# A change to a kernel

A Trainium2 kernel in raw Bass. Each change is traced through the code before it is run; then its result is given, and at the end why.

## The inputs

From the reference program:

~~~python
kernel_name = 'mk_xattn_seq_d2_seqx_r8_d2d27d'
~~~

The reference program's inputs, by name, type and shape:

~~~text
x: float32 [4, 256, 256]
ctx_2048: float32 [4, 512, 256]
mask_BxS2_bf1: bool [4, 512]
L0_xattn_ln1_w: float32 [256]
L0_xattn_ln1_b: float32 [256]
L0_xattn_q_w: float32 [256, 256]
L0_xattn_q_b: float32 [256]
L0_xattn_k_w: float32 [256, 256]
L0_xattn_k_b: float32 [256]
L0_xattn_v_w: float32 [256, 256]
L0_xattn_v_b: float32 [256]
L0_xattn_cproj_w: float32 [256, 256]
L0_xattn_cproj_b: float32 [256]
L0_xattn_ln2_w: float32 [256]
L0_xattn_ln2_b: float32 [256]
L0_xattn_fc_w: float32 [256, 1024]
L0_xattn_fc_b: float32 [1024]
L0_xattn_proj_w: float32 [1024, 256]
L0_xattn_proj_b: float32 [256]
L1_xattn_w_q: float32 [256, 256]
L1_xattn_w_k: float32 [256, 256]
L1_xattn_w_v: float32 [256, 256]
L1_xattn_w_o: float32 [256, 256]
L1_xattn_alpha: float32 []
~~~

## The kernel

This version passes the check below. Parts that the changes do not touch are left out, as marked.

~~~python
from contextlib import ExitStack
import concourse.bass as bass
from concourse import mybir
F32 = mybir.dt.float32
F32R = mybir.dt.float32r
BF16 = mybir.dt.bfloat16
U8 = mybir.dt.uint8
ACT = mybir.ActivationFunctionType
ALU = mybir.AluOpType
AX = mybir.AxisListType
P = 128
B, LQ, D = 4, 256, 256
LK = 512
H, HD = 16, 16
# ... lines 15 to 18 left out
DC = D // P
# ... lines 20 to 24 left out
HC = P // HD
SLOTS = 8
VW = HD + 1
TERMS_Q = (0, 0, 1, 0, 1, 2)
TERMS_K = (0, 1, 0, 2, 1, 0)
ROW_MASK = len(TERMS_Q) * HD
ROW_MAX = ROW_MASK + 1
ROWS = ROW_MAX + 3 * GH
MASKED = 2.0 ** 126
Q_SCALE = HD ** -0.5
L1_SCALE = D ** -0.5
NS = NG * SLOTS
START = 7
U_CT, U_ZT, U_Q, U_K, U_V, PRE_USES = 0, 2, 3, 4, 6, 8
FIRST_ORDER = (U_CT, U_CT + 1, U_ZT, U_K, U_Q, U_K + 1, U_V, U_V + 1)
LN1_AT = 7
PRE_AT = {7: 0, 8: 1, 9: 2, 10: 3, 14: 4, 19: 5}
V_AT = {37: 0, 38: 1}
POST_AT = {7: "OT", 8: "NT", 9: "CP", 12: "ZT", 14: "F0", 15: "F1", 17: "F2", 19: "F3", 20: "PJ0", 21: "PJ1",
           22: "CT0", 23: "PJ2", 24: "CT1", 25: "PJ3", 26: "CX", 27: "HT", 29: "G", 30: "S0", 31: "S1",
           34: "PT0", 35: "PT1", 36: "PC", 37: "DL"}
EARLY_AT = {8: 0, 9: 1, 10: 2, 12: 3, 15: 4, 22: 5}
LATE_AT = {7: "OT", 9: "NT", 11: "CP", 14: "ZT", 16: "F0", 19: "F1", 22: "F2", 23: "PJ0", 24: "F3",
           28: "PJ1", 29: "CT0", 30: "PJ2", 32: "CT1", 33: "PJ3", 34: "CX", 37: "HT", 38: "G", 41: "S0",
           43: "S1", 46: "PT0", 47: "PT1", 50: "PC", 51: "DL"}
PREP_AT = {16: "WT", 18: "WO", 20: "WC", 21: "CB", 22: "WF0", 24: "WF1", 25: "WP0", 28: "WP1", 40: "END"}
PREP_LOW_AT = {17: "WT", 19: "WO", 21: "WC", 23: "CB", 24: "WF0", 27: "WF1", 32: "WP0", 35: "WP1"}
GELU_CUBE, GELU_TANH, GELU_Y, GELU_SPLIT = 1, 2, 3, 4
LOAD_AT = 8
MAX_TILES = ((0, 1), (2, 3), (4,), (5,), (6,), (7,), (), ())
SPLIT_AT, ROWS_AT, O_AT = 5, 6, 5
PV_AT = {1: (0, 1), 3: (2, 3)}
(W_OT, W_NT, W_CP, W_ZT, W_F, W_PJ, W_CT, W_HT, W_G, W_S, W_PT, W_PC, W_DL) = 0, 2, 3, 4, 5, 9, 10, 12, 13, 14, 16, 18, 19
STEP_USES = {"OT": (W_OT, W_OT + 1), "NT": (W_NT,), "CP": (W_CP,), "ZT": (W_ZT,), "F0": (W_F,), "F1": (W_F + 1,),
             "F2": (W_F + 2,), "F3": (W_F + 3,), "PJ0": (W_PJ,), "CT0": (W_CT,), "CT1": (W_CT + 1,), "HT": (W_HT,),
             "G": (W_G,), "S0": (W_S,), "S1": (W_S + 1,), "PT0": (W_PT,), "PT1": (W_PT + 1,), "PC": (W_PC,), "DL": (W_DL,)}
PREP_USES = ("WT", "WO", "CB")
TAIL_AT = {7: "WTH", 8: "WTL", 9: "C20", 13: "C21", 17: "CW0", 20: "CW1", 25: "O0 O1", 29: "N0", 32: "O2",
           34: "O3 CPa N1", 36: "CPb", 37: "K4", 39: "ZT K4", 40: "F0", 42: "F1", 43: "F2", 44: "F3",
           46: "PJ0", 48: "PJ1 PJ2", 51: "PJ3", 52: "HT0", 57: "HT1", 60: "S0", 61: "S1", 63: "PT0 PT1",
           68: "DL0 DL1"}
LAST_SLOT = 70
TAIL_USES = (("WTH", 0), ("WTL", 0), ("C20", 0), ("C21", 0), ("CW0", 0), ("CW1", 0), ("O0", 1), ("O1", 2),
             ("N0", 1), ("O2", 2), ("CP", 0), ("O3", 1), ("N1", 2), ("ZT", 3), ("F0", 4), ("F1", 1),
             ("F2", 2), ("F3", 5), ("H0", 0), ("H1", 5), ("HT0", 3), ("HT1", 4), ("S0", 1), ("S1", 2), ("PT0", 3),
             ("PT1", 4), ("DL0", 5), ("DL1", 0))
TAIL_BANKS = 6
TAIL_SPLITS = ("C20", "C21", "CW0", "CW1", "N0", "N1", "ZT", "HT0", "HT1", "PT0", "PT1")
POST_SPLITS = [W_NT, W_ZT, W_CT, W_CT + 1, W_HT, W_G, W_PT, W_PT + 1, W_PC]
# ... lines 74 to 79 stand in the diff
        def sb(name, shape, dt=F32):
            return stack.enter_context(nc.sbuf_tensor(name, shape, dt))
        def ps(name, shape):
            return stack.enter_context(nc.psum_tensor(name, shape, F32))
        def sem(name):
            return stack.enter_context(nc.semaphore(name))
        ident = sb("ident", [P, P])
        ident_b = sb("ident_b", [P, P], BF16)
        sel_small = sb("sel_small", [3 * GH, GH])
        def pair(name, shape):
            return sb(name + "_h", shape, F32R), sb(name + "_l", shape, F32R)
        with nc.sbuf_tensor("c2_h", [P, DC, LK], F32R) as c2_h, nc.sbuf_tensor("c2_l", [P, DC, LK], F32R) as c2_l:
            c2 = c2_h, c2_l
        wq = pair("wq", [P, DC, D])
        wk = pair("wk", [P, DC, D])
        wv = pair("wv", [P, DC, D])
        wc = pair("wc", [P, DC, D])
# ... lines 97 to 103 left out
        bq = sb("bq", [P, DC])
# ... lines 105 to 119 left out
        qf = sb("qf", [P, DC, LQ])
        qp = sb("qp", [P, 3, DC, LQ], BF16)
        with nc.sbuf_tensor("cw_h", [P, TK, D], F32R) as cw_h, nc.sbuf_tensor("cw_l", [P, TK, D], F32R) as cw_l:
# ... lines 123 to 125 left out
        with nc.sbuf_tensor("q_stack", [ROWS, H, LQ], BF16) as q_stack, nc.sbuf_tensor("k_stack", [ROWS, H, LK], BF16) as k_stack:
# ... lines 127 to 134 left out
        with nc.sbuf_tensor("probs", [P, 2, GH, TK, LQ], F32) as probs:
# ... lines 136 to 140 left out
        with nc.sbuf_tensor("raw_late", [P, 5 * DC * D + 2 * FC * D], F32) as raw_late:
# ... lines 142 to 147 left out
        with nc.sbuf_tensor("ft2", [P, 2, 2 * LQ], F32) as ft2:
# ... lines 149 to 167 left out
        ft = [ft2[:, 0, :], ft2[:, 1, :],
              qf[:].rearrange("p c n -> p (c n)")]
# ... lines 170 to 176 left out
        work_ps = ps("work_ps", [P, 2, 512])
# ... lines 178 to 190 left out
        tail_hi, tail_xb, tail_rden, tail_ln, tail_rstd = (
            sem("tail_hi"), sem("tail_xb"), sem("tail_rden"), sem("tail_ln"), sem("tail_rstd"))
        tail_z2, tail_hb, tail_max, tail_d = sem("tail_z2"), sem("tail_hb"), sem("tail_max"), sem("tail_d")
        tail_square, tail_cube, tail_th = sem("tail_square"), sem("tail_cube"), sem("tail_th")
        tail_y, tail_y_hi, tail_y_lo = sem("tail_y"), sem("tail_y_hi"), sem("tail_y_lo")
        sel_in = sem("sel_in")
        pool_step = sem("pool_step")
        consts = sem("consts")
        dve_const = sem("dve_const")
        vec_ps, vec_done = sem("vec_ps"), sem("vec_done")
        bq_ps, bq_done, prep_ps, prep_done = sem("bq_ps"), sem("bq_done"), sem("prep_ps"), sem("prep_done")
        w_hi, w_lo = sem("w_hi"), sem("w_lo")
        prep_step, sel_done = sem("prep_step"), sem("sel_done")
        ln1_step, z1_done = sem("ln1_step"), sem("z1_done")
        rstd1, rstd2 = sem("rstd1"), sem("rstd2")
        pre_full, pre_free, pre_hi = sem("pre_full"), sem("pre_free"), sem("pre_hi")
        mask_done, row_done = sem("mask_done"), sem("row_done")
# ... lines 208 to 214 stand in the diff
        pv_done, o_done = sem("pv_done"), sem("o_done")
        post_full = [sem("post_full0"), sem("post_full1")]
        post_free = [sem("post_free0"), sem("post_free1")]
        post_hi = sem("post_hi")
        cx_high, cx_split, xb_done, rden_done = sem("cx_high"), sem("cx_split"), sem("xb_done"), sem("rden_done")
        h1_done, ln2_step, z2_done, hb_done = sem("h1_done"), sem("ln2_step"), sem("z2_done"), sem("hb_done")
        square, cube, tanh_done = sem("square"), sem("cube"), sem("tanh_done")
        y_done, y_hi, y_split = sem("y_done"), sem("y_hi"), sem("y_split")
        max1, d_step = sem("max1"), sem("d_step")
        def await_(eng, s, n):
            if not isinstance(n, int) or n > 0:
                eng.wait_ge(s, n)
        def await_alone(eng, s, n):
            await_(eng, s, n)
            if not isinstance(n, int):
                eng.nop(nofuse=True)
        def await_loaded(eng, first, second, b):
            if b == 1:
                eng.wait_ge(second, 16)
            else:
                await_(eng, first, 16 * (b + (b == 0)))
        def steps_at(b):
            return LATE_AT if b == B - 2 else POST_AT
        def pre_at(b):
            return EARLY_AT if b == 1 else PRE_AT
        def pre_place(b, n):
            return FIRST_ORDER.index(n) if b == 0 else n
        def pre_use(b, n):
            return PRE_USES * b + pre_place(b, n) + 1
        def work_uses():
# ... lines 245 to 248 left out
            for b in range(B):
                for at in range(START, LAST_SLOT if b == B - 1 else START + NS):
# ... lines 251 to 253 left out
                    if b < B - 1 and at in V_AT:
                        new.append(("pre", b + 1, U_V + V_AT[at]))
                    step = steps_at(b - 1).get(at) if b > 0 else None
                    new += [("post", b - 1, n) for n in STEP_USES.get(step, ())]
                    if b == 0 and PREP_AT.get(at) in PREP_USES:
                        new.append(("prep", 0, PREP_AT[at]))
# ... lines 260 to 270 left out
        def pre_bank(b, n):
            if b == 0 and pre_place(b, n) % 3 == 0:
                return spare_ps
            return work_ps[:, work_bank("pre", b, n), :]
# ... lines 275 to 277 left out
        def await_bank(eng, kind, b, n):
# ... lines 279 to 284 left out
            if kind == "pre":
                eng.wait_ge(pre_free, PRE_USES if b == 0 else pre_use(b, n))
            elif kind == "post":
                eng.wait_ge(post_free[bank], post_use(b, n)[1] + 1)
            elif n == "WO":
                eng.wait_ge(w_lo, 4)
            else:
                eng.wait_ge(prep_done, 1 if n == "WT" else 2)
# ... lines 293 to 301 left out
            return max([i for i in range(max(0, n - 3), n) if s2_bank(i // NS, i % NS) == s2_bank(b, s)], default=-1) + 1
        def split_count(b, n):
            return len(POST_SPLITS) * b + POST_SPLITS.index(n) + 1
        def tail_use(name):
            at = [n for n, _ in TAIL_USES].index(name)
            bank = TAIL_USES[at][1]
            return bank, [k for _, k in TAIL_USES[:at + 1]].count(bank)
        def tail_steps(at):
            return TAIL_AT.get(at, "").split()
        def tail_chunks(at):
            return [int(step[1]) for step in tail_steps(at) if step[0] == "F"]
        def by_head(ap):
            return ap.rearrange("p (h x) -> p x h", h=GH)
        def parts_of(ap):
            return ap.rearrange("p (x h) -> p x h", h=GH)
        def group(g):
            return slice(g * GH, (g + 1) * GH)
        def rows_of(g):
# ... lines 320 to 326 stand in the diff
        def run(eng, iteration, prologue, epilogue):
            prologue()
            iteration(0, True, False)
            for b in range(1, B - 1):
                iteration(b, False, False)
            iteration(B - 1, False, True)
            epilogue()
        def slots(b, last):
            for at in range(START, START + NS):
                ab = b + 1 if at >= NS else b
                yield at, ab, at % NS // SLOTS, at % SLOTS, not (last and at >= NS)
        def probs1(b):
            return pcx[:].rearrange("p (t k) d -> p t (k d)", t=TQ)
        def wait_residual(eng, b):
            eng.wait_ge(h_in, 16 * (b + 1))
        def wait_context(eng, b):
            eng.wait_ge(pcx_in, 16 * (b + 1))
# ... lines 344 to 352 left out
        def _(sp):
            def load_pre(b):
                await_alone(sp, pre_full, PRE_USES * (b - 1) + U_ZT + 1)
                sp.dma_start(xz[:], x[b].rearrange("(p t) d -> p t d", t=TQ)).then_inc(x_in, 16)
                await_alone(sp, row_done, b)
                sp.dma_start(mask_u[:], mask[b:b + 1, :].partition_broadcast(P) if isinstance(b, int)
                             else mask[bass.ds(b, 1), :].partition_broadcast(P)).then_inc(mask_in, 16)
                await_alone(sp, pre_full, PRE_USES * (b - 1) + U_CT + DC)
                sp.dma_start(cx[:], ctx[b].rearrange("(p k) d -> p k d", k=TK)).then_inc(cx_in, 16)
            def stack_queries(b, g):
                made = ((pre_free, pre_use(b, U_Q)), (qm_done, b + 1), (q_parts, b + 1))
                for part, (sem_, n) in enumerate(made):
                    sp.wait_ge(sem_, n)
                    for i in [i for i, p in enumerate(TERMS_Q) if p == part]:
                        sp.dma_start(q_stack[i * HD:(i + 1) * HD, group(g), :], qp[rows_of(g), part, g // 2, :]).then_inc(stacked[g], 16)
            def stack_keys(b, g):
                c = g // 2
                sp.wait_ge(row_done, b + 1)
                sp.dma_start(k_stack[ROW_MASK:ROW_MASK + 1, group(g), :],
                             mask_row[0:1, :].unsqueeze(1).to_broadcast([1, GH, LK])).then_inc(stacked[g], 16)
                made = ((kh_done, 2 * b + c + 1), (km_done, 2 * b + c + 1), (k_parts, 2 * b + c + 1))
                for part, (sem_, n) in enumerate(made):
                    sp.wait_ge(sem_, n)
                    for i in [i for i, p in enumerate(TERMS_K) if p == part]:
                        sp.dma_start(k_stack[i * HD:(i + 1) * HD, group(g), :], kp[rows_of(g), part, c, :]).then_inc(stacked[g], 16)
            def stack_group(b, g):
                await_(sp, s2_full, NS * (b - 1) + SLOTS * (g + 1))
                stack_queries(b, g)
                stack_keys(b, g)
            def prologue():
                sp.dma_start(xz[:], x[0].rearrange("(p t) d -> p t d", t=TQ)).then_inc(x_in, 16)
                sp.dma_start(cx[:], ctx[0].rearrange("(p k) d -> p k d", k=TK)).then_inc(cx_in, 16)
                for dst, v in ((bk, k_b), (qb, q_b)):
                    for c in range(DC):
                        sp.dma_start(dst[:, c:c + 1], v.rearrange("(h x) -> x h", h=GH)[32 * c:32 * c + 32, :].unsqueeze(2),
                                     allow_slow_non_contiguous=True).then_inc(bias_in, 16)
                sp.wait_ge(pre_full, U_CT + DC)
                sp.dma_start(cx[:], ctx[1].rearrange("(p k) d -> p k d", k=TK)).then_inc(cx_in, 16)
# ... lines 391 to 400 stand in the diff
                        stack_group(1, g)
                    return
                if not last:
                    load_pre(b + 1)
                else:
                    sp.wait_ge(pre_full, PRE_USES * b + U_ZT + 1)
                    sp.dma_start(xz[:], x[b].rearrange("(p t) d -> p t d", t=TQ)).then_inc(last_h_in, 16)
                stack_group(b, 3)
                if not last:
                    for g in range(3):
                        stack_group(b + 1, g)
            def epilogue():
                for t in range(TQ):
                    bank, count = tail_use(f"DL{t}")
                    sp.wait_ge(tail_free[bank], count)
                    sp.dma_start(out[B - 1].rearrange("(p t) d -> p t d", t=TQ)[:, t, :], xz[:, t, :]).then_inc(h_free, 16)
                sp.wait_ge(h_free, 16 * (B + TQ))
            run(sp, iteration, prologue, epilogue)
        @block.tensor
        def _(pe):
            def product(o, w, wi, v, vi, n, start=True, stop=True):
                for k in range(n):
                    for i, (a, c) in enumerate(((0, 0), (0, 1), (1, 0))):
                        mm = pe.matmul(o, wi(w[a], k), vi(v[c], k), start=start and k == 0 and i == 0,
                                       stop=stop and k == n - 1 and i == 2)
                return mm
            def products(terms, w, v, n, fresh, whole, start=True, stop=True):
                early, late = (((0, 0), (0, 1)), (1, 0)) if fresh is w else (((0, 0), (1, 0)), (0, 1))
                for i, (o, wi, vi) in enumerate(terms):
                    for k in range(n):
                        for a, c in early:
                            pe.matmul(o, wi(w[a], k), vi(v[c], k), start=start and i == k == a == c == 0, stop=False)
                whole()
                for i, (o, wi, vi) in enumerate(terms):
                    for k in range(n):
                        mm = pe.matmul(o, wi(w[late[0]], k), vi(v[late[1]], k), start=False,
                                       stop=stop and i == len(terms) - 1 and k == n - 1)
                return mm
            def pre(b, n):
                at = pre_place(b, n)
# ... lines 441 to 446 stand in the diff
                        for t in range(TQ):
                            mm = pe.transpose(pre_bank(b, n)[:, c * LQ + t * P:c * LQ + (t + 1) * P], xz[:, t, chunk(c)], ident[:])
                elif n < U_Q:
                    c = n - U_CT
                    pe.wait_ge(cx_in, 16 * (b + 1))
                    for k in range(TK):
                        mm = pe.transpose(pre_bank(b, n)[:, chunk(k)], cx[:, k, chunk(c)], ident[:])
                elif n == U_Q:
                    for c in range(DC):
                        mm = product(pre_bank(b, n)[:, c * LQ:(c + 1) * LQ], wq, lambda w, k: w[:, k, chunk(c)],
                                     zT, lambda v, k: v[:, k, :], DC)
                elif n < U_V:
                    c = n - U_K
                    mm = product(pre_bank(b, n), wk, lambda w, k: w[:, k, chunk(c)],
                                 cT, lambda v, k: v[:, k, :], DC)
                else:
                    for i in range(2):
                        t = 2 * (n - U_V) + i
                        mm = product(pre_bank(b, n)[:, i * D:(i + 1) * D], cT, lambda v, k: v[:, k, chunk(t)],
                                     wv, lambda w, k: w[:, k, :], DC)
                mm.then_inc(pre_full, 1)
            def max_tile(b, g, s):
# ... lines 469 to 472 left out
                await_(pe, s1_free, s1_before(b, SLOTS * g + s))
                if n == SLOTS:
                    pe.wait_ge(pre_free, PRE_USES)
                pe.matmul(s1[:, s1_bank(b, SLOTS * g + s), :], q_stack[0:ROW_MAX, hd, chunk(t)], k_stack[0:ROW_MAX, hd, :],
                          start=True, stop=True).then_inc(s1_full, 1)
            def max_rows(b, g):
                pe.wait_ge(max_split, NG * b + g + 1)
                await_(pe, o_done, NG * b + g - 1)
# ... lines 481 to 483 left out
            def exp_tile(b, g, s):
                hd = g * GH + s // 2
                n = NS * b + SLOTS * g + s
                await_(pe, s2_free, s2_before(b, SLOTS * g + s))
                for i in range(2):
                    k = 2 * (s % 2) + i
                    mm = pe.matmul(s2[:, s2_bank(b, SLOTS * g + s), i * LQ:(i + 1) * LQ], k_stack[:, hd, chunk(k)], q_stack[:, hd, :],
                                   start=True, stop=True)
                mm.then_inc(s2_full, 1)
            def pv(b, g, k):
                if k == 0:
                    await_(pe, s2_free, NS * b + SLOTS * (g + 1))
                    pe.wait_ge(pre_free, PRE_USES * (b + 1))
# ... lines 497 to 594 left out
            def tail(step):
                def open_(name):
# ... lines 597 to 599 left out
                    elif bank == 0:
                        pe.wait_ge(pre_free, PRE_USES * B)
# ... lines 602 to 721 left out
            def prepare(step):
# ... lines 723 to 729 left out
                elif step == "WT":
                    pe.wait_ge(wo_in, 32)
                    await_bank(pe, "prep", 0, "WT")
                    for c in range(DC):
                        for k in range(DC):
                            mm = pe.transpose(work_ps[:, work_bank("prep", 0, "WT"), c * D + k * P:c * D + (k + 1) * P], raw_l1[3][:, k, chunk(c)], ident[:])
                    mm.then_inc(prep_ps, 1)
                elif step == "CB":
                    pe.wait_ge(wc_in, 16 * NG)
                    pe.wait_ge(prep_step, 1)
                    await_bank(pe, "prep", 0, "CB")
                    for k in range(DC):
                        pe.matmul(work_ps[:, work_bank("prep", 0, "CB"), 0:D], h[:, k, 0:P], raw_c[:, k, :], start=k == 0, stop=k == DC - 1)
                    pe.wait_ge(wf_in, 16)
                    for f in range(FC):
                        for k in range(DC):
                            mm = pe.matmul(work_ps[:, work_bank("prep", 0, "CB"), D + f:D + f + 1], raw_f[:, k, chunk(f)],
                                           vecs[:, V_LN2B + k:V_LN2B + k + 1], start=k == 0, stop=k == DC - 1)
                    mm.then_inc(prep_ps, 1)
                elif step == "WO":
                    pe.wait_ge(prep_done, 1)
                    await_bank(pe, "prep", 0, "WO")
                    for c in range(DC):
                        for k in range(DC):
                            mm = pe.matmul(work_ps[:, work_bank("prep", 0, "WO"), c * D:(c + 1) * D], raw_l1[2][:, k, chunk(c)], z2[:, k, :],
                                           start=k == 0, stop=k == DC - 1)
                    mm.then_inc(prep_ps, 1)
                elif step == "END":
                    pe.wait_ge(prep_done, 2)
                    pe.wait_ge(w_lo, 9)
            def prologue():
# ... lines 761 to 775 left out
                pe.wait_ge(bq_done, 1)
# ... lines 777 to 780 left out
                pre(0, U_Q)
# ... lines 782 to 784 left out
                pre(0, U_V)
                pre(0, U_V + 1)
                pe.wait_ge(bq_done, 3)
# ... lines 788 to 795 left out
            def attend(b, g, s, part):
                if part == 0:
# ... lines 798 to 815 left out
            def iteration(b, first, last):
                for at, ab, g, s, attends in slots(b, last):
# ... lines 818 to 821 left out
                    if not last and at in V_AT:
                        pre(b + 1, U_V + V_AT[at])
# ... lines 824 to 827 left out
                    if first and at in PREP_AT:
                        prepare(PREP_AT[at])
# ... lines 830 to 834 left out
            def epilogue():
                for at in range(START + NS, LAST_SLOT):
                    tail_slot(at)
                    if at in steps_at(B - 2):
                        post(B - 2, steps_at(B - 2)[at])
            run(pe, iteration, prologue, epilogue)
        @block.scalar
        def _(act):
            def pre(b, n):
                if U_K <= n < U_V:
                    return
                act.wait_ge(pre_full, pre_use(b, n))
                if n < U_Q:
                    dst = zT[0][:].rearrange("p c n -> p (c n)") if n == U_ZT else cT[0][:, n - U_CT, :]
                    act.activation(dst, pre_bank(b, n), ACT.Copy).then_inc(pre_hi, 1)
                elif n == U_Q:
                    await_stacked(act, range(NG), b)
# ... lines 852 to 858 stand in the diff
                    a.then_inc(pre_free, 1)
                elif n >= U_V:
                    i = n - U_V
                    await_(act, pv_done, NG * b)
                    act.activation(vals[:, 2 * i:2 * i + 2, :, 0:HD],
                                   pre_bank(b, n).rearrange("p (t h d) -> p t h d", t=2, h=H), ACT.Copy).then_inc(pre_free, 1)
            def first_queries(part):
                for i in [i for i, p in enumerate(TERMS_Q) if p == part]:
                    act.dma_start(q_stack[i * HD:(i + 1) * HD, group(0), :], qp[rows_of(0), part, 0, :]).then_inc(stacked[0], 16)
            def query_middle(b):
                act.wait_ge(qr_done, b + 1)
                act.activation(qp[:, 1, :, :], qf[:], ACT.Copy).then_inc(qm_done, 1)
            def key_high(b, c):
                await_stacked(act, (2 * c, 2 * c + 1), b)
                act.wait_ge(pre_free, pre_use(b, U_K + c))
                act.activation(kp[:, 0, c, :], kf[:], ACT.Copy).then_inc(kh_done, 1)
            def key_middle(b, c):
                act.wait_ge(kr_done, 2 * b + c + 1)
                act.activation(kp[:, 1, c, :], kf[:], ACT.Copy).then_inc(km_done, 1)
            def rows(b, g):
                act.wait_ge(rows_ps, NG * b + g + 1)
                act.activation(q_stack[ROW_MASK:ROWS, g * GH:(g + 1) * GH, :],
                               om_rows[ROW_MASK:ROWS, :].unsqueeze(1).to_broadcast([ROWS - ROW_MASK, GH, LQ]),
                               ACT.Copy).then_inc(rows_in, 1)
            def exp(b, g, s):
                if s == 0:
                    await_(act, pv_done, NG * b + g - 1)
# ... lines 886 to 1000 left out
            def pre_slot_end(b, at):
                if pre_at(b).get(at - 2) == U_Q:
# ... lines 1003 to 1015 left out
            def prepare(step):
# ... lines 1017 to 1020 left out
                elif step == "WO":
                    act.wait_ge(prep_ps, 3)
                    act.activation(wo[0][:].rearrange("p c n -> p (c n)"), work_ps[:, work_bank("prep", 0, "WO"), :], ACT.Copy).then_inc(w_hi, 1)
                elif step == "WC":
# ... lines 1025 to 1035 left out
            def prologue():
# ... lines 1037 to 1045 left out
                    row += n
                act.dma_start(raw_k, k_w.rearrange("(c p) n -> p c n", p=P)).then_inc(wk_in, 16)
                act.dma_start(raw_q, q_w.rearrange("(c p) n -> p c n", p=P)).then_inc(wq_in, 16)
                act.dma_start(mask_u[:], mask[0:1, :].partition_broadcast(P)).then_inc(mask_in, 16)
                act.dma_start(raw_v, v_w.rearrange("(c p) n -> p c n", p=P)).then_inc(wv_in, 16)
                pre(0, U_CT)
                act.wait_ge(wq_in, 16)
                act.wait_ge(vec_done, 2)
                for k in range(DC):
                    a = act.activation(parts_of(wq[0][:, k, :]), by_head(raw_q[:, k, :]), ACT.Copy, scale=lnq[:, k:k + 1])
                a.then_inc(w_hi, 1)
                pre(0, U_CT + 1)
                pre(0, U_ZT)
                act.wait_ge(bq_ps, 1)
                act.activation(qk_row, s1[0:1, 1, 0:D], ACT.Copy).then_inc(bq_done, 1)
                act.wait_ge(wv_in, 16)
                act.activation(wv[0][:], raw_v, ACT.Copy).then_inc(w_hi, 1)
                key_high(0, 0)
# ... lines 1064 to 1071 stand in the diff
                act.wait_ge(q_parts, 1)
                first_queries(2)
                act.wait_ge(sel_done, 1)
                act.activation(sel[:], sel_small[:].unsqueeze(2).to_broadcast([3 * GH, GH, LK]), ACT.Copy).then_inc(consts, 1)
                act.wait_ge(consts, 2)
                act.dma_start(k_stack[ROW_MAX:ROWS, :, :].rearrange("p (g h) n -> p g (h n)", g=NG),
                             sel[:].rearrange("p h n -> p (h n)").unsqueeze(1).to_broadcast([3 * GH, NG, GH * LK])).then_inc(sel_in, 16)
                key_high(0, 1)
                key_middle(0, 1)
                prepare("WA")
                pre(0, U_V)
                pre(0, U_V + 1)
                rows(0, 0)
                for s in range(START):
                    attend(0, 0, s)
            def attend(b, g, s):
                nb, ng = ahead(b, g)
                pb_, pg = behind(b, g)
# ... lines 1090 to 1094 left out
            def iteration(b, first, last):
                for at, ab, g, s, attends in slots(b, last):
# ... lines 1097 to 1100 left out
                    if not last and at in V_AT:
                        pre(b + 1, U_V + V_AT[at])
                    if not first:
                        post_slot(b - 1, at)
                    elif at in PREP_AT:
                        prepare(PREP_AT[at])
# ... lines 1107 to 1127 left out
        def _(dve):
            def norm_stats(src, st, step, b):
# ... lines 1130 to 1137 left out
                dve.tensor_scalar(st[:, :, 8], st[:, :, 7], EPS, None, ALU.add).then_inc(step, 1)
# ... lines 1139 to 1147 left out
            def pre(b, n):
                if n < U_Q:
# ... lines 1150 to 1154 left out
                    dve.tensor_tensor(dst, pre_bank(b, n), hi.bitcast(F32), ALU.subtract).then_inc(pre_free, 1)
                elif U_K <= n < U_V:
                    c = n - U_K
                    dve.wait_ge(pre_full, pre_use(b, n))
                    dve.wait_ge(mask_done, b + 1)
                    if b == 0 and c == 1:
                        dve.wait_ge(pre_free, pre_use(b, U_Q))
                    await_(dve, k_parts, 2 * b + c)
                    dve.scalar_tensor_tensor(kf[:], pre_bank(b, n), bk[:, c:c + 1], mask_f[:], ALU.add, ALU.mult)\
                       .then_inc(pre_free, 1)
            def query_rest(b):
                dve.wait_ge(pre_free, pre_use(b, U_Q))
                dve.tensor_tensor(qf[:], qf[:], qp[:, 0, :, :], ALU.subtract).then_inc(qr_done, 1)
            def query_low(b):
                dve.wait_ge(qm_done, b + 1)
                dve.tensor_tensor(qp[:, 2, :, :], qf[:], qp[:, 1, :, :], ALU.subtract).then_inc(q_parts, 1)
# ... lines 1171 to 1180 left out
            def post(b, step):
# ... lines 1182 to 1192 left out
                elif step == "OT":
                    for t in range(TQ):
                        o = full(W_OT + t).rearrange("p (h e) -> p h e", h=H)
                        dve.reciprocal(rden[:, t, :], o[:, :, HD]).then_inc(rden_done, 1)
                        dve.wait_ge(rden_done, 2 * b + t + 1)
                        dve.tensor_tensor(z2[:, t, :].rearrange("p (h d) -> p h d", h=H), o[:, :, 0:HD],
                                          rden[:, t, :].unsqueeze(2).to_broadcast([P, H, HD]), ALU.mult)\
# ... lines 1200 to 1202 left out
                elif step == "CP":
                    o = full(W_CP)
                    dve.wait_ge(xb_done, b + 1)
                    dve.tensor_tensor(h[:].rearrange("p t n -> p (t n)"), o, h[:].rearrange("p t n -> p (t n)"), ALU.add)\
# ... lines 1207 to 1210 left out
                elif step == "PJ3":
                    o = full(W_PJ)
                    dve.wait_ge(hb_done, b + 1)
                    dve.tensor_tensor(h[:].rearrange("p t n -> p (t n)"), o, h[:].rearrange("p t n -> p (t n)"), ALU.add)\
# ... lines 1215 to 1225 left out
                elif step == "DL":
# ... lines 1227 to 1234 left out
                    for t in range(TQ):
                        i = dve.scalar_tensor_tensor(h[:, t, :], o[:, t * D:(t + 1) * D], stat1[:, 3, t:t + 1], h[:, t, :],
                                                     ALU.mult, ALU.add)
                    i.then_inc(post_free[work_bank("post", b, W_DL)], 1)
            def gelu_cube(b, i):
                f = ft[i % 3]
                dve.wait_ge(square, 4 * b + i + 1)
                dve.scalar_tensor_tensor(f, f, 1.0 / GELU_CUBIC, fx[i % 3], ALU.add, ALU.mult).then_inc(cube, 1)
            def gelu_y(b, i):
                dve.wait_ge(tanh_done, 4 * b + i + 1)
                dve.scalar_tensor_tensor(fx[i % 3], ft[i % 3], 1.0, fx[i % 3], ALU.add, ALU.mult)\
# ... lines 1246 to 1253 left out
            def prepare(step):
# ... lines 1255 to 1259 left out
                elif step == "WT":
                    dve.wait_ge(prep_ps, 2)
                    dve.tensor_copy(z2[:].rearrange("p c n -> p (c n)"), work_ps[:, work_bank("prep", 0, "WT"), :]).then_inc(prep_done, 1)
                elif step == "CB":
                    dve.wait_ge(bc_in, 48)
                    dve.wait_ge(prep_ps, 4)
                    dve.tensor_tensor(cb[:], work_ps[:, work_bank("prep", 0, "CB"), 0:D], cb[:], ALU.add).then_inc(h_free, 16)
                    dve.tensor_tensor(bf[:], work_ps[:, work_bank("prep", 0, "CB"), D:D + FC], vecs[:, V_FCB:VECS], ALU.add).then_inc(prep_done, 1)
                elif step == "WO":
                    low_weights(wo[1][:].rearrange("p c n -> p (c n)"), work_ps[:, work_bank("prep", 0, "WO"), :],
                                wo[0][:].rearrange("p c n -> p (c n)"), 4)
                elif step == "WC":
# ... lines 1272 to 1282 left out
            def prologue():
# ... lines 1284 to 1286 left out
                dve.memset(q_stack[ROW_MASK:ROWS, 0:HC, :], 1.0).then_inc(dve_const, 1)
# ... lines 1288 to 1295 left out
                for k in range(DC):
                    i = dve.tensor_copy(parts_of(wk[0][:, k, :]), by_head(raw_k[:, k, :]))
                i.then_inc(wk_hi, 1)
                pre(0, U_CT)
                pre(0, U_CT + 1)
                dve.wait_ge(w_hi, 1)
                for k in range(DC):
                    i = dve.scalar_tensor_tensor(parts_of(wq[1][:, k, :]), by_head(raw_q[:, k, :]), lnq[:, k:k + 1],
                                                 parts_of(wq[0][:, k, :]).bitcast(F32), ALU.mult, ALU.subtract)
                i.then_inc(w_lo, 1)
                pre(0, U_ZT)
                take_mask(0)
                dve.wait_ge(bias_in, 64)
                pre(0, U_K)
                dve.wait_ge(bq_ps, 2)
                dve.tensor_tensor(bq[:], s1[:, 0, 0:DC], qb[:], ALU.add).then_inc(bq_done, 1)
                dve.wait_ge(bq_done, 2)
                dve.tensor_scalar(bq[:], bq[:], Q_SCALE, None, ALU.mult).then_inc(bq_done, 1)
# ... lines 1314 to 1319 stand in the diff
                dve.memset(q_stack[ROW_MASK:ROWS, HC:H, :], 1.0).then_inc(dve_const, 1)
                pre(0, U_K + 1)
                dve.memset(vals[:, :, :, HD:VW], 1.0).then_inc(post_free[1], 1)
                for s in range(SLOTS):
                    take_max(0, 0, s)
                prepare("WA")
                for s in range(START):
                    attend(0, 0, s)
            def attend(b, g, s):
                nb, ng = ahead(b, g)
                if not (isinstance(nb, int) and nb == B):
                    for i in MAX_TILES[s]:
                        take_max(nb, ng, i)
            def post_slot(b, at):
                if is_f(b, at - GELU_Y):
                    gelu_y(b, chunk_of(b, at - GELU_Y))
                if at - 1 in steps_at(b):
                    post(b, steps_at(b)[at - 1])
# ... lines 1338 to 1342 left out
            def pre_slot(b, at):
# ... lines 1344 to 1348 left out
                if at - 1 in pre_at(b):
                    if pre_at(b)[at - 1] == U_Q:
                        take_mask(b)
                    pre(b, pre_at(b)[at - 1])
            def tail(step):
# ... lines 1354 to 1372 left out
                elif step[0] == "O":
# ... lines 1374 to 1378 left out
                    dve.reciprocal(rden_z[:, :, heads], o[:, :, :, HD]).then_inc(tail_rden, 1)
                    dve.wait_ge(tail_rden, g + 1)
                    free(dve.tensor_tensor(z2_z.rearrange("p t (h d) -> p t h d", h=H)[:, :, heads, :], o[:, :, :, 0:HD],
                                           rden_z[:, :, heads].unsqueeze(3).to_broadcast([P, TQ, GH, HD]), ALU.mult), step)
# ... lines 1383 to 1385 left out
                elif step == "CPb":
                    o = full("CP")
                    dve.wait_ge(tail_xb, 1)
                    free(dve.tensor_tensor(xz[:].rearrange("p t n -> p (t n)"), o, xz[:].rearrange("p t n -> p (t n)"), ALU.add), "CP")
# ... lines 1390 to 1394 left out
                elif step == "PJ3":
                    dve.wait_ge(tail_hb, 1)
                    for t in range(TQ):
                        o = full(f"H{t}")
                        free(dve.tensor_tensor(xz[:, t, :], o[:, 0:D], xz[:, t, :], ALU.add), f"H{t}")
# ... lines 1400 to 1413 left out
                elif step[:2] == "DL":
                    t = int(step[2])
                    dve.wait_ge(tail_d, 2 * t + 2)
                    free(dve.scalar_tensor_tensor(xz[:, t, :], full(step)[:, 0:D], stat_z[:, 3, t:t + 1], xz[:, t, :],
                                                  ALU.mult, ALU.add), step)
            def tail_slot(at):
                for i in tail_chunks(at - GELU_Y):
                    dve.wait_ge(tail_th, i + 1)
                    dve.scalar_tensor_tensor(fx_z[:, i, :], ft_z[:, i, :], 1.0, fx_z[:, i, :], ALU.add, ALU.mult).then_inc(tail_y, 1)
# ... lines 1423 to 1430 left out
                for i in tail_chunks(at - GELU_CUBE):
                    dve.wait_ge(tail_square, i + 1)
                    dve.scalar_tensor_tensor(ft_z[:, i, :], ft_z[:, i, :], 1.0 / GELU_CUBIC, fx_z[:, i, :], ALU.add, ALU.mult)\
                       .then_inc(tail_cube, 1)
            def iteration(b, first, last):
                for at, ab, g, s, attends in slots(b, last):
# ... lines 1437 to 1440 left out
                    elif at in PREP_LOW_AT:
                        prepare(PREP_LOW_AT[at])
# ... lines 1443 to 1455 left out
        def _(pool):
# ... lines 1457 to 1459 left out
            def split_max(b, g):
                step = 3 * (NG * b + g)
                part = [max_cols[:, :, ROW_MAX + i:ROWS:3] for i in range(3)]
                neg = neg_max[:, g % 2, :, :]
                pool.wait_ge(s1_free, NS * b + SLOTS * (g + 1))
                await_(pool, rows_ps, NG * b + g)
                pool.tensor_copy(part[0], neg).then_inc(max_step, 1)
                pool.wait_ge(max_step, step + 1)
                pool.tensor_tensor(max_rest[:], neg, part[0], ALU.subtract).then_inc(max_step, 1)
                pool.wait_ge(max_step, step + 2)
                pool.tensor_copy(part[1], max_rest[:]).then_inc(max_step, 1)
                pool.wait_ge(max_step, step + 3)
                pool.tensor_tensor(part[2], max_rest[:], part[1], ALU.subtract).then_inc(max_split, 1)
# ... lines 1473 to 1476 left out
            def mask_row_of(b):
                await_alone(pool, mask_done, b + 1)
                await_stacked(pool, range(NG), b)
                pool.tensor_scalar(mask_row[:], mask_f[0:1, :], -1.0, MASKED, ALU.add, ALU.mult).then_inc(row_done, 1)
            def query_rest(b):
                pool.wait_ge(pre_free, pre_use(b, U_Q))
                pool.tensor_tensor(qf[:], qf[:], qp[:, 0, :, :], ALU.subtract).then_inc(qr_done, 1)
            def query_low(b):
                pool.wait_ge(qm_done, b + 1)
                pool.tensor_tensor(qp[:, 2, :, :], qf[:], qp[:, 1, :, :], ALU.subtract).then_inc(q_parts, 1)
# ... lines 1487 to 1492 left out
            def pre_slot(b, at):
                before = pre_at(b).get(at - 1, 0)
                two_before = pre_at(b).get(at - 2, 0)
                if before == U_Q:
# ... lines 1497 to 1500 left out
                if pre_at(b).get(at - 3) == U_Q:
# ... lines 1502 to 1504 left out
            def post(b, step):
                if step == "NT":
                    wait_residual(pool, b)
                    pool.tensor_tensor(h[:], h[:], cb[:].unsqueeze(1).to_broadcast([P, TQ, D]), ALU.add).then_inc(xb_done, 1)
                elif step == "CP":
                    rstd(ln2, ln2_step, b, rstd2)
                elif step == "PJ0":
                    pool.wait_ge(z2_done, b + 1)
                    pool.tensor_tensor(h[:], h[:], pb[:].unsqueeze(1).to_broadcast([P, TQ, D]), ALU.add).then_inc(hb_done, 1)
                elif step[0] == "F":
                    i = int(step[1])
                    bank, count = post_use(b, W_F + i)
                    if i == 2:
                        pool.wait_ge(q_parts, min(b + 3, B) if isinstance(b, int) else b + 3)
# ... lines 1519 to 1532 left out
            def prologue():
# ... lines 1534 to 1537 left out
                                   pattern=[[-1, P]], channel_multiplier=1).then_inc(pool_step, 1)
                pool.affine_select(out=sel_small[:], in_=sel_small[:], compare_op=ALU.is_ge, fill=0.0, base=0,
                                   pattern=[[-3, GH]], channel_multiplier=1).then_inc(pool_step, 1)
                pool.memset(minus_half[:], -0.5).then_inc(pool_step, 1)
                pool.wait_ge(pool_step, 5)
                pool.affine_select(out=sel_small[:], in_=sel_small[:], compare_op=ALU.is_ge, fill=0.0, base=2,
                                   pattern=[[3, GH]], channel_multiplier=-1).then_inc(sel_done, 1)
                pool.tensor_scalar(ident_b[:], ident[:], 1.0, None, ALU.mult).then_inc(consts, 1)
                rstd(ln1, ln1_step, 0, rstd1)
                pool.wait_ge(wk_hi, 1)
                for k in range(DC):
                    i = pool.tensor_tensor(parts_of(wk[1][:, k, :]), by_head(raw_k[:, k, :]),
                                           parts_of(wk[0][:, k, :]).bitcast(F32), ALU.subtract)
                i.then_inc(wk_lo, 1)
                mask_row_of(0)
                pool.wait_ge(vec_done, 1)
                pool.tensor_scalar(h[:, :, 0:P], vecs[:, V_VB:V_VB + DC].unsqueeze(2).to_broadcast([P, DC, P]), 1.0, None, ALU.mult)\
                    .then_inc(prep_step, 1)
# ... lines 1556 to 1561 stand in the diff
                split_max(0, 0)
                for i, w in ((2, l1_v), (3, l1_o)):
                    pool.dma_start(raw_l1[i], w.rearrange("(c p) n -> p c n", p=P)).then_inc(wo_in, 16)
                for g in range(NG):
                    pool.dma_start(raw_c[rows_of(g), g // 2, :], cproj_w.rearrange("(j x d) n -> x j d n", j=GH, x=NG)[g]).then_inc(wc_in, 16)
                for s in range(START):
                    attend(0, 0, s)
            def tail(step):
                if step == "C20":
                    pool.wait_ge(last_h_in, 16)
                    pool.tensor_tensor(xz[:], xz[:], cb[:].unsqueeze(1).to_broadcast([P, TQ, D]), ALU.add).then_inc(tail_xb, 1)
                elif step == "CPb":
                    rstd(ln1, tail_ln, 0, tail_rstd)
                elif step[0] == "F":
                    i = int(step[1])
                    if i == 0:
                        pool.wait_ge(tail_z2, 1)
                        pool.tensor_tensor(xz[:], xz[:], pb[:].unsqueeze(1).to_broadcast([P, TQ, D]), ALU.add).then_inc(tail_hb, 1)
# ... lines 1580 to 1635 left out
~~~

## The check

Each version is built for the chip and then run in the instruction-level simulator with its race detector on. The run must end, and the outputs must be finite and agree with the reference within bounds. A version can fail by a data race, a semaphore race, a deadlock, NaN or inf, wrong values, a read of memory that it has not written, or a refusal by the build. The simulator fills memory that was never written with NaN and refuses most reads of bytes that still belong to an earlier tile. The race detector takes semaphore waits and drains, with what follows from them, as order. Queue order serves between TensorE's matmuls and transposes, except in the row-tile case below; on another engine it does not order a compute instruction's write after an earlier compute instruction's read, whatever the distance. It also counts as data races, when nothing orders them, two engines on one PSUM bank and 32-partition quadrant, reads included; two matmuls from different row tiles of one tiling mode into one bank and quadrant; and two Pool instructions in which different Q7 cores both read or both write the same 16 partitions, the cores being counted from each operand's start partition. A wait on an engine's compute instruction covers its earlier compute instructions. Most reads of SBUF or PSUM bytes last written under another tensor's name are refused, padding included.

## Change 1, to the kernel above

~~~diff
--- before.py
+++ after.py
@@ -74,6 +74,7 @@
 PRE_SPLITS = [U_CT, U_CT + 1, U_ZT]
 V_LN1W, V_LN1B, V_VB, V_LN2W, V_LN2B, V_FCB, VECS = 0, 2, 4, 6, 8, 10, 18
 STACK_DMAS = 2 * len(TERMS_Q) + 1
+LATE_QUERIES = 2, 3
 def build(nc, x, ctx, mask, ln1_w, ln1_b, q_w, q_b, k_w, k_b, v_w, v_b, cproj_w, cproj_b, ln2_w, ln2_b,
           fc_w, fc_b, proj_w, proj_b, l1_q, l1_k, l1_v, l1_o, alpha, out):
     with ExitStack() as stack:
@@ -208,7 +209,9 @@
         qr_done, qm_done, q_parts = sem("qr_done"), sem("qm_done"), sem("q_parts")
         kh_done, kr_done, km_done, k_parts = (
             sem("kh_done"), sem("kr_done"), sem("km_done"), sem("k_parts"))
+        first_qf = sem("first_qf")
         stacked = [sem(f"stacked{g}") for g in range(NG)]
+        late_stacked = [sem("late_stacked0"), sem("late_stacked1")]
         s1_full, s1_free = sem("s1_full"), sem("s1_free")
         s2_full, s2_free = sem("s2_full"), sem("s2_free")
         max_step, max_split, rows_ps, rows_in = sem("max_step"), sem("max_split"), sem("rows_ps"), sem("rows_in")
@@ -320,7 +323,10 @@
             return slice(g % 2 * P // 2, (g % 2 + 1) * P // 2)
         def await_stacked(eng, groups, n):
             for g in groups:
-                await_(eng, stacked[g], 16 * STACK_DMAS * n)
+                late = g in LATE_QUERIES and n > 0
+                await_(eng, stacked[g], 16 * (STACK_DMAS * n - (len(TERMS_Q) if late else 0)))
+                if late and n == 1:
+                    eng.wait_ge(late_stacked[g % 2], 16 * len(TERMS_Q))
         def chunk(i):
             return slice(i * P, (i + 1) * P)
         block = stack.enter_context(nc.Block())
@@ -391,10 +397,13 @@
                 for i, w in ((0, l1_q), (1, l1_k)):
                     sp.dma_start(raw_l1[i], w.rearrange("(p c) n -> p c n", c=DC)).then_inc(wa_in, 16)
                 stack_keys(0, 0)
+                sp.wait_ge(pre_free, pre_use(0, U_Q))
+                for i in [i for i, p in enumerate(TERMS_Q) if p == 0]:
+                    sp.dma_start(q_stack[i * HD:(i + 1) * HD, group(0), :], qp[rows_of(0), 0, 0, :]).then_inc(stacked[0], 16)
                 stack_keys(0, 1)
                 stack_queries(0, 1)
-                stack_group(0, 2)
-                stack_group(0, 3)
+                stack_keys(0, 2)
+                stack_keys(0, 3)
             def iteration(b, first, last):
                 if first:
                     for g in range(3):
@@ -441,6 +450,8 @@
                 if b > 0:
                     await_bank(pe, "pre", b, n)
                 await_(pe, pre_free, PRE_USES * b + n if b > 0 else max(at - 2, DC if n == U_K else U_ZT + 1) if n > U_ZT else at - 2)
+                if b == 0 and n == U_V + 1:
+                    pe.wait_ge(qr_done, 1)
                 if n == U_ZT:
                     pe.wait_ge(z1_done, b + 1)
                     for c in range(DC):
@@ -852,7 +863,7 @@
                     await_(act, q_parts, b)
                     if b == 0:
                         act.wait_ge(pre_free, pre_use(b, U_K))
-                    for c in range(DC):
+                    for c in range(DC if b > 0 else 0):
                         act.activation(qf[:, c, :], pre_bank(b, n)[:, c * LQ:(c + 1) * LQ], ACT.Identity, bias=bq[:, c:c + 1])
                     for c in range(DC):
                         a = act.activation(qp[:, 0, c, :], pre_bank(b, n)[:, c * LQ:(c + 1) * LQ], ACT.Identity, bias=bq[:, c:c + 1])
@@ -1064,8 +1075,6 @@
                 key_middle(0, 0)
                 act.wait_ge(bq_done, 3)
                 pre(0, U_Q)
-                act.wait_ge(pre_free, pre_use(0, U_Q))
-                first_queries(0)
                 query_middle(0)
                 act.wait_ge(qm_done, 1)
                 first_queries(1)
@@ -1314,6 +1323,11 @@
                 key_rest(0, 0)
                 low_weights(wv[1][:], raw_v, wv[0][:], 2)
                 key_low(0, 0)
+                dve.wait_ge(bq_done, 3)
+                dve.wait_ge(pre_full, pre_use(0, U_Q))
+                for c in range(DC):
+                    dve.tensor_scalar(qf[:, c, :], pre_bank(0, U_Q)[:, c * LQ:(c + 1) * LQ], bq[:, c:c + 1], None, ALU.add).then_inc(first_qf, 1)
+                dve.wait_ge(first_qf, DC)
                 query_rest(0)
                 dve.memset(om[:], 0.0).then_inc(post_free[0], 1)
                 query_low(0)
@@ -1556,6 +1570,12 @@
                 pool.dma_start(mask_u[:], mask[1:2, :].partition_broadcast(P)).then_inc(next_mask_in, 16)
                 pool.wait_ge(pre_full, pre_use(0, U_ZT))
                 pool.dma_start(xz[:], x[1].rearrange("(p t) d -> p t d", t=TQ)).then_inc(next_x_in, 16)
+                for part, (sem_, n) in enumerate(((pre_free, pre_use(0, U_Q)), (qm_done, 1), (q_parts, 1))):
+                    pool.wait_ge(sem_, n)
+                    for g in LATE_QUERIES:
+                        for i in [i for i, p in enumerate(TERMS_Q) if p == part]:
+                            pool.dma_start(q_stack[i * HD:(i + 1) * HD, group(g), :], qp[rows_of(g), part, g // 2, :])\
+                                .then_inc(late_stacked[g % 2], 16)
                 key_rest(0, 1)
                 key_low(0, 1)
                 pool.wait_ge(dve_const, 2)
~~~

### Trace

1. The hunks, in order.
   - Constant `LATE_QUERIES = 2, 3`: group indices only.
   - New semaphores `first_qf`, `late_stacked0`, `late_stacked1`.
   - `await_stacked`: thresholds on `stacked[2]` and `stacked[3]` drop by six DMAs, with a further wait on `late_stacked` when n == 1.
   - SP prologue: the part-0 queries of group 0 move here; the queries of groups 2 and 3 leave SP.
   - PE `pre`: `qr_done >= 1` is added before `U_V + 1` at b == 0.
   - ACT `pre(0, U_Q)`: the two activations that write `qf` are skipped at b == 0.
   - ACT prologue: `pre_free` wait and `first_queries(0)` are removed.
   - DVE prologue: two `tensor_scalar` instructions read the `U_Q` PSUM bank and write `qf`.
   - Pool prologue: twelve DMAs fill `q_stack` for groups 2 and 3.

2. DMA counts. `TERMS_Q = (0, 0, 1, 0, 1, 2)` gives three part-0 terms, two part-1 terms and one part-2 term, six per group. `STACK_DMAS` is 2*6+1 = 13. For group 2 at b = 0, SP issues only `stack_keys`: one mask row plus six, so 7 DMAs, 112. The new threshold at n = 1 is 16*(13-6) = 112, with `late_stacked[0]` at 96 from six Pool DMAs. At n = 2 the threshold is 16*(26-6) = 320 = 112+208. Group 3 uses `late_stacked[1]` in the same way. For group 0, keys give 7, SP part 0 gives 3, and ACT parts 1 and 2 give 2+1; the sum is 13. All waits are for full totals, so partial completions of the DMAs cannot satisfy them. The counts agree.

3. Does the moved group-0 DMA read finished data? SP does `sp.wait_ge(pre_free, pre_use(0, U_Q))`. `FIRST_ORDER.index(U_Q)` is 4, so the value is 5. The fifth increment follows ACT's `a.then_inc(pre_free, 1)` on the last `qp[:, 0, ...]` write. ACT itself waited for `pre_use(0, U_K)` = 4 before that write, and DVE's `pre(0, U_K + 1)` waits for 5 before adding 6. So 5 means that part 0 is complete. Pool's waits `pre_free` 5, `qm_done` 1 and `q_parts` 1 cover the three parts likewise.

4. Can the new waits form a cycle? SP holds at `pre_free` 5 after `stack_keys(0, 0)`. That needs `k_parts` 1, which DVE's `key_low(0, 0)` supplies. Pool holds until `q_parts` 1, which DVE's `query_low(0)` supplies before DVE reaches `pre(0, U_K + 1)`. Pool's `key_rest(0, 1)` comes after that in either case. DVE's `query_low` needs `qm_done` from ACT's `query_middle(0)`, which needs `qr_done` from DVE's `query_rest(0)`, which needs `pre_free` 5. No printed line makes ACT wait on SP or Pool before `query_middle(0)`; at b = 0 `await_stacked(act, range(NG), 0)` waits for nothing. PE's added `qr_done` wait stands at `U_V + 1`, after `pre(0, U_Q)` has been issued. The bodies of `key_rest` and `key_low` are left out. No cycle shows in the printed lines.

5. Does the PE wait protect the bank from its next writer? `pre_bank` gives `spare_ps` for places 0, 3 and 6; the others use `work_ps`, which has two banks. `U_Q` has place 4 and `U_V + 1` place 7. With places 1, 2, 4, 5, 7 alternating over two banks, 4 and 7 share one (the body of `work_uses` is left out). DVE's `query_rest` increments `qr_done` after its new reads, and a wait on an engine's compute instruction covers its earlier compute instructions. So `qr_done` 1 orders the new reads before that overwrite. This closes.

6. `qf` now belongs to DVE at b == 0. The writes `dve.tensor_scalar(qf[:, c, :], ...)` each increment `first_qf`, and `dve.wait_ge(first_qf, DC)` waits for both before `query_rest(0)` reads `qf`. ACT's `query_middle` waits for `qr_done` 1. The Trainium skill's VectorE page warns that the DRAIN does not make a same-engine read-after-write safe; the semaphore supplies that order here. Operands: one fp32 PSUM tensor input, a `[P, 1]` SBUF scalar and an SBUF output, which is legal. `bq` is complete at `bq_done` 3.

7. Who else touches the `U_Q` bank while DVE reads it? ACT at b == 0 still runs `act.activation(qp[:, 0, c, :], pre_bank(b, n)[:, c * LQ:(c + 1) * LQ], ...)` for c = 0 and 1. Its preceding waits are `pre_full` 5, `bq_done` 3 and `pre_free` 4.

8. DVE's new reads take the same `pre_bank(0, U_Q)` over all 128 partitions: columns 0-255 and then 256-511, one 2 KiB bank. Their preceding waits are `bq_done` 3 and `pre_full` 5. Is DVE put behind ACT? The wait that would do so, `pre_free` 5, stands in `query_rest(0)`: `dve.wait_ge(pre_free, pre_use(b, U_Q))`, which comes after both reads. Is ACT put behind DVE? ACT's `pre_free` 4 comes from DVE's `pre(0, U_K)`, before the new reads, and `bq_done` 3 from the bias scaling, also before them. `first_qf` is awaited only by DVE. ACT waits on `qr_done` only after its own reads.

9. Could the calls in front of DVE's reads order them indirectly? `low_weights(wv[1][:], raw_v, wv[0][:], 2)` consumes ACT's `wv[0]` copy, which ACT issues before `key_high(0, 0)`. `key_low(0, 0)` consumes `kp[:, 1, 0, :]`, which ACT's `key_middle(0, 0)` makes; that call stands before `act.wait_ge(bq_done, 3)` and `pre(0, U_Q)`. An increment by `key_middle` therefore covers ACT work up to that point and not the `U_Q` activations. The wait lines inside both helpers are left out, but the products they need are older than the `U_Q` reads, so no shown edge runs from those reads to DVE.

10. Are two reads a fault? The Trainium skill's PSUM page says that two engines in one bank and quadrant at once raise a collision, ScalarE read against VectorE read included, and colliding readers mostly get wrong data. The check likewise counts reads by two engines in one bank and quadrant as a data race. Both engines become ready on the same `pre_full` increment, so overlap is natural as well as permitted.

11. Weighing. The DMA counts, the handover of `qf` and the bank's next overwrite all hold. The pair in steps 7 to 9 has no order either way and occurs in the prologue, on every run. The forecast is a PSUM bank race between ACT's part-0 query copy and DVE's new `qf` read. It is met before any output is compared; the residual doubt is a wait hidden in the omitted helpers.

Verdict before the run: it fails with a data race (chance of passing: 5 in 100).

### Result

The version failed with a data race.

~~~text
PsumBankConflict: PSUM bank conflict (core 0): DVE READ(work_ps) and the earlier Activation READ(work_ps) both use PSUM bank 6, partitions 0-31, and nothing orders them: the earlier instruction is Activation instruction #22 and engine DVE is only synchronized with Activation instructions through #20.
Prior Instruction I-2902 : ACT Activation out=[dt.bfloat16@qp_set+256:[[1536, 128], [1, 256]]] in=[dt.float32@work_ps_set+256:[[1024, 128], [1, 256]], dt.float32@bq_set+1:[[2, 128], [1, 1]], 1, 0] func=ActivationFunctionType.Identity  update:S[pre_free]++1
Current Instruction I-3679 : DVE TensorScalarPtr wait:S[pre_full]>=5 out=[dt.float32@qf_set:[[512, 128], [1, 256]]] in=[dt.float32@work_ps_set:[[1024, 128], [1, 256]], dt.float32@bq_set:[[2, 128], [1, 1]]] op0=AluOpType.add reverse0=False op1=AluOpType.bypass reverse1=False apply_transpose=False is_tensor_scalar_addr=False is_scalar_tensor_tensor=False is_tensor_tensor_scan=False negate_second_output=False  update:S[first_qf]++1
~~~

## Trying a fix

Step 8 found it. Earlier instruction: Activation #22, the c = 1 query copy, reading `work_ps` at +256 and incrementing `pre_free`. Current: DVE's c = 0 `tensor_scalar`, behind `pre_full` 5 and synchronized only through Activation #20. `pre_free` 5 must stand before the `qf` writes.

~~~diff
--- before.py
+++ after.py
@@ -1326,4 +1326,5 @@
                 dve.wait_ge(bq_done, 3)
                 dve.wait_ge(pre_full, pre_use(0, U_Q))
+                dve.wait_ge(pre_free, pre_use(0, U_Q))
                 for c in range(DC):
                     dve.tensor_scalar(qf[:, c, :], pre_bank(0, U_Q)[:, c * LQ:(c + 1) * LQ], bq[:, c:c + 1], None, ALU.add).then_inc(first_qf, 1)
~~~

`pre_free` 5 comes from ACT's last `U_Q` read, so both DVE reads follow both ACT reads, and `qr_done` 1 still holds back PE's next write. No cycle arises: ACT needs only `pre_full` 5, `pre_free` 4 and `bq_done` 3, all supplied before DVE stops. The counts stay as they were. The remaining risk is a fault behind the first one, in the Pool DMAs or a left-out user of `qp`, `qf` or `q_stack`; the printed waits cover these. Chance of passing: 88 in 100.

The patched version passed the check.

The run confirms that the race is gone; the patched version was not run on a chip. The patch cures the fault and gives up only the overlap of ACT's and DVE's reads of one bank, which the bank rule forbids. Making ACT await `first_qf` 2 before its `qp` copies would order them the other way. "ACT needs only `pre_full` 5, `pre_free` 4 and `bq_done` 3" omits ACT's earlier `act.wait_ge(kr_done, 2 * b + c + 1)`. "the printed waits cover these" cannot hold for a left-out user.

## Why change 1 failed

The check's rule decides: two engines on one bank and quadrant need an order between them, reads included and whatever the columns. In the kernel before the change ACT alone read the `U_Q` product in this bank, for both `qf` and `qp`, and DVE waited for `pre_free` 5 before using `qf`.

A chip is exposed too: the Trainium skill's PSUM page gives ScalarE-read against VectorE-read as an error with mostly wrong data. Whether these two overlap in time on a chip is not run.

The trace in hindsight. Steps 7 to 9 decided it, and they hold: the waits on both sides were listed, and the wait that would order the reads was found after DVE's.

Step 9 rested on the left-out bodies of `low_weights` and `key_low`; the message settles that neither orders DVE behind the ACT read it names. Step 5 rested on the left-out `work_uses`. Step 10's "Both engines become ready on the same `pre_full` increment" is a guess: DVE must also finish `key_low(0, 0)`. The patched version keeps the late Pool queries, the lowered thresholds and PE's wait for `qr_done` 1, so the simulator accepts them together with the added wait; none was tested alone.

To carry over. When a copy out of PSUM is moved to a second engine while the first still reads that bank, look for an order between the two reads themselves, by one wait or a chain of waits, that holds back the later one; a wait that guards only the later use of the copy does not order them.
